# A change to a kernel

A Trainium2 kernel in Tile for eight cores. Each change is traced through the code before it is run; then its result is given, and at the end why.

## The inputs

From the reference program:

~~~python
kernel_name = 'mk_vit_tower_cls_d1_tok_img1024_r4_d35e48'
~~~

The reference program's inputs, by name, type and shape, before any split over the cores:

~~~text
x: bfloat16 [4, 512, 256, 4]
cls_tok: bfloat16 [1, 1, 256]
L0_tok_W0: bfloat16 [512, 256]
L0_tok_W1: bfloat16 [512, 256]
L0_tok_Wo: bfloat16 [256, 512]
L0_attn_Wq1: bfloat16 [256, 256]
L0_attn_Wq2: bfloat16 [256, 256]
L0_attn_Wk1: bfloat16 [256, 256]
L0_attn_Wk2: bfloat16 [256, 256]
L0_attn_Wv: bfloat16 [256, 512]
L0_attn_Wc: bfloat16 [512, 256]
L0_attn_lq1: bfloat16 [16, 16]
L0_attn_lk1: bfloat16 [16, 16]
L0_attn_lq2: bfloat16 [16, 16]
L0_attn_lk2: bfloat16 [16, 16]
L0_ffn_router_w: bfloat16 [64, 256]
L0_ffn_correction_bias: bfloat16 [64]
L0_ffn_up_w: bfloat16 [64, 256, 128]
L0_ffn_down_w: bfloat16 [64, 128, 256]
L0_ffn_shared_up_w: bfloat16 [256, 512]
L0_ffn_shared_down_w: bfloat16 [512, 256]
~~~

## The kernel

This version passes the check below. Parts that the changes do not touch are left out, as marked.

~~~python
import contextlib
import math
import ml_dtypes
import numpy as np
import concourse.bass as bass
import concourse.tile as tile
from concourse import mybir
BF = mybir.dt.bfloat16
F32 = mybir.dt.float32
ALU = mybir.AluOpType
ACTF = mybir.ActivationFunctionType
AX = mybir.AxisListType
LAMBDA_INIT = 0.8 - 0.6 * math.exp(-0.3 * (2 - 1))
LN_EPS = 1e-5
NEG = -1.0e30
BIGMASK = 3.0e38
SAFE = 40.0
BSCALE = 33.0
def input_shard_spec():
    return {"x": (("core_a", "core_b"), None, None, None)}
def _consts():
    ident = np.eye(128, dtype=np.float32)
# ... lines 23 to 34 left out
    st = np.concatenate([ident, aug, bdm.reshape(128, 256), eye32, hsel], axis=1)
    m1 = np.zeros((2, 128, 256), np.float32)
    mm = np.zeros((2, 128, 64), np.float32)
# ... lines 38 to 52 left out
    pt = np.concatenate([mm, m1], axis=2)
    rows = np.zeros((128, 129), np.float32)
# ... lines 55 to 58 left out
def kernel(tc, ins, outs):
    nc = tc.nc
    PE, ACT, DVE, POOL, SP = nc.tensor, nc.scalar, nc.vector, nc.gpsimd, nc.sync
    out = outs[0]
    mm = PE.matmul
# ... lines 64 to 69 left out
    with contextlib.ExitStack() as es:
        wp = es.enter_context(tc.sbuf_pool(name="wp", bufs=1))
        ps = es.enter_context(tc.psum_pool(name="ps", bufs=1))
        dr = es.enter_context(tc.tile_pool(name="dr", bufs=1, space=bass.MemoryType.DRAM))
        def PS(dtype=F32):
            return ps.tile([128, 2, 512 if dtype == F32 else 1024], dtype, tag="s", bufs=2, name="pss")
        def P1(shape, dtype=F32, tag="p", name="psx"):
            return ps.tile(shape, dtype, tag=tag, bufs=2 if tag == "p" else 1, name=name + tag)
        def W(shape, dtype, name, tag=None):
            return wp.tile(shape, dtype, name=name, tag=tag or name, bufs=1)
        stt = W([128, st_np.shape[1]], BF, "stt")
        ptt = W([128, pt_np.shape[2]], BF, "ptt")
        rows = W([128, 129], F32, "rows")
# ... lines 83 to 88 left out
        def xload(eng, H, o):
            p_ = par if o == 0 else 1 - par
            eng.dma_start(
                out=x_sb[:, 2 * H + o, :],
                in_=xv[bass.ds(p_, 1), 128 * H : 128 * H + 128, :].rearrange("o n f -> (o n) f"),
            )
# ... lines 95 to 138 left out
        ident = stt[:, 0:128]
# ... lines 140 to 152 left out
        wkp = W([128, 2, 8, 4, 32], BF, "wkp")
# ... lines 154 to 160 left out
        LI = 1.0 - LAMBDA_INIT
# ... lines 162 to 186 left out
        DVE.tensor_reduce(out=grm[:], in_=grs[:], axis=AX.X, op=ALU.max)
        pf = P1([1, 2, 128], BF, tag="m")
        for a in range(2):
            PE.transpose(out=pf[:, a, :], in_=grm[:, a : a + 1], identity=ident)
        fl = W([1, 2], F32, "fl")
        DVE.tensor_reduce(out=fl[:], in_=pf[:], axis=AX.X, op=ALU.max)
        fbb = W([1, 1], BF, "fbb")
        DVE.tensor_tensor(out=fbb[:], in0=fl[:, 0:1], in1=fl[:, 1:2], op=ALU.add)
        fli = W([1, 1], mybir.dt.int32, "fli")
        DVE.tensor_scalar(out=fli[:], in0=fbb[:], scalar1=SAFE / BSCALE, scalar2=None, op0=ALU.is_gt)
        pnb = P1([128, 1], tag="m")
        mm(out=pnb[:], lhsT=augr, rhs=fbb[:], start=True, stop=True)
        nb = W([128, 1], F32, "nb")
        DVE.tensor_copy(out=nb[:], in_=pnb[:])
# ... lines 201 to 203 left out
        w0t, w1t, xt = (wallt[:, i] for i in range(3))
        wot = W([128, 4, 256], BF, "wot")
        def ecopy(eng, o, i):
            if eng is ACT:
                ACT.copy(out=o, in_=i)
            else:
                DVE.tensor_copy(out=o, in_=i)
        xs = x_sb[:].rearrange("p j (d e) -> p j d e", e=4)
        pwt = PS(BF)[:].rearrange("p a (k t f) -> p a k t f", k=2, t=4)
        for a, wsrc in enumerate((w0, w1)):
            for kt in range(2):
                for t in range(4):
                    PE.transpose(out=pwt[:, a, kt, t, :], in_=wsrc[:, t, kt * 128 : kt * 128 + 128], identity=ident)
        for a in range(2):
            ACT.copy(out=wallt[:, a], in_=pwt[:, a].rearrange("p k t f -> p k (t f)"))
        def at(H, n, k=0):
            return slice(n * H + k, n * H + k + n) if isinstance(H, int) else bass.ds(n * H + k, n)
        def xtr(H):
            pt = P1([128, 2, 2, 128], BF)
            for o in range(2):
                for kt in range(2):
                    PE.transpose(out=pt[:, kt, o, :], in_=xs[:, slice(2 * H + o, 2 * H + o + 1) if isinstance(H, int) else bass.ds(2 * H + o, 1), kt * 128 : kt * 128 + 128, 0].rearrange("p o c -> p (o c)"), identity=ident)
            DVE.tensor_copy(out=xt[:, :, at(H, 256)], in_=pt[:].rearrange("p k j f -> p k (j f)"))
        hid = W([128, 4, 512], BF, "hid")
        grelu = W([128, 4, 512], BF, "grelu")
        def mlp(H):
            c = at(H, 256)
            for e2 in range(2):
                es_ = slice(2 * e2, 2 * e2 + 2)
                pgu = PS()[:].rearrange("p a (e c) -> p a e c", e=2)
                pg, pu = pgu[:, 0], pgu[:, 1]
                for w_, p_ in ((w0t, pg), (w1t, pu)):
                    for u in range(2):
                        et = 2 * e2 + u
                        for kt in range(2):
                            i_ = mm(out=p_[:, u, :], lhsT=w_[:, kt, et * 128 : et * 128 + 128], rhs=xt[:, kt, c], start=kt == 0, stop=kt == 1)
                            if u == 0 and kt == 0 and isinstance(H, int):
                                tc.keep_in_program_order(i_)
                ACT.activation(out=grelu[:, es_, c], in_=pg, func=ACTF.Relu)
                DVE.tensor_tensor(out=hid[:, es_, c], in0=pu, in1=grelu[:, es_, c], op=ALU.mult)
        def wotr():
            pt = P1([128, 4, 2, 128], BF)
            for et in range(4):
                for dt in range(2):
                    PE.transpose(out=pt[:, et, dt, :], in_=wo[:, dt, et * 128 : et * 128 + 128], identity=ident)
            for k, eng in enumerate((ACT, DVE)):
                ecopy(eng, wot[:, 2 * k : 2 * k + 2], pt[:, 2 * k : 2 * k + 2].rearrange("p e d f -> p e (d f)"))
        def rstd_from_var(dst, var, n, scale=1.0, bias=None):
            ACT.activation(out=dst, in_=var, func=ACTF.Ln, scale=scale, bias=(bias if bias is not None else eps_t)[0:n, :])
            ACT.activation(out=dst, in_=dst, func=ACTF.Exp, scale=-0.5)
        mhalf = W([128, 4], F32, "mhalf")
        POOL.memset(mhalf[:], -0.5)
        def rstd_pool(dst, var, n, eps):
            POOL.tensor_scalar(out=dst, in0=var, scalar1=eps, scalar2=None, op0=ALU.add)
            w_ = dst.shape[1]
            POOL.tensor_tensor(out=dst, in0=dst, in1=mhalf[0:n, 0:w_] if len(dst.shape) == 2 else mhalf[0:n, 0:w_].unsqueeze(2), op=ALU.pow)
        hnt = W([128, 2, 512], BF, "hnt")
        def lnh_a(H, x_=""):
            bn = W([128, 2, 6], F32, f"bn{x_ or H}")
            mv = W([128, 2, 2], F32, f"mv{x_ or H}")
            ph = P1([128, 2, 256])
            for o in range(2):
                for et in range(4):
                    hc = slice(256 * H + 128 * o, 256 * H + 128 * o + 128) if isinstance(H, int) else bass.ds(256 * H + 128 * o, 128)
                    mm(out=ph[:, o, :], lhsT=hid[:, et, hc], rhs=wot[:, et, :], start=et == 0, stop=et == 3)
                DVE.bn_stats(out=bn[:, o, :], in_=ph[:, o, :])
                DVE.bn_aggr(out=mv[:, o, :], in_=bn[:, o, :])
            return ph, mv
        def lnh_r(H, st, x_=""):
            ph, mv = st
            rs = W([128, 2, 1], F32, f"rs{x_ or H}")
            nb_ = W([128, 1], F32, f"nbb{x_ or H}")
            hn = wp.tile([128, 2, 256], BF, tag="hn", bufs=2, name="hnx")
            rstd_from_var(rs[:], mv[:, :, 1:2], 128)
            DVE.scalar_tensor_tensor(out=nb_[:], in0=mv[:, 1, 0:1], scalar=-1.0, in1=rs[:, 1, :], op0=ALU.mult, op1=ALU.mult)
            DVE.tensor_scalar(out=hn[:, 0, :], in0=ph[:, 0, :], scalar1=mv[:, 0, 0:1], scalar2=rs[:, 0, :], op0=ALU.subtract, op1=ALU.mult)
            ACT.activation(out=hn[:, 1, :], in_=ph[:, 1, :], func=ACTF.Identity, scale=rs[:, 1, :], bias=nb_[:])
            return hn
        def lnh_b(H, hn):
            pt = P1([128, 2, 2, 128], BF)
            for kt in range(2):
                for o in range(2):
                    PE.transpose(out=pt[:, kt, o, :], in_=hn[:, o, kt * 128 : kt * 128 + 128], identity=ident)
            for kt in range(2):
                ecopy(
                    (DVE, ACT)[kt],
                    hnt[:, kt, at(H, 256)].rearrange("p (a o i) -> p o a i", o=2, i=64),
                    pt[:, kt, :, :].rearrange("p o (a i) -> p o a i", i=64),
                )
        def lnh(H, x_=""):
            lnh_b(H, lnh_r(H, lnh_a(H, x_), x_))
        q2 = W([128, 8, 256], BF, "q2")
        hnt_own = hnt[:].rearrange("p k (j c) -> p k j c", c=128)[:, :, :, 0:64]
        def qproj(H, t4s=(0, 1)):
            for t4 in t4s:
                pq = P1([128, 4, 128])
                for u in range(4):
                    for kt in range(2):
                        mm(
                            out=pq[:, u, :].rearrange("p (j c) -> p j c", c=64),
                            lhsT=wqp[:, kt, 4 * t4 + u, :, :].rearrange("p a b -> p (a b)"),
                            rhs=hnt_own[:, kt, 2 * H : 2 * H + 2, :],
                            start=kt == 0,
                            stop=kt == 1,
                        )
                ts_ = slice(4 * t4, 4 * t4 + 4)
                o = q2[:, ts_, 128 * H : 128 * H + 128]
                DVE.scalar_tensor_tensor(out=o, in0=pq, scalar=0.25, in1=negm[:, ts_, 128 * H : 128 * H + 128], op0=ALU.mult, op1=ALU.add)
        def kproj(H, t4):
            pk2 = PS()[:].rearrange("p a (t c) -> p a t c", t=2)
            for a in range(2):
                pk = pk2[:, a]
                t0 = 4 * t4 + 2 * a
                for u in range(2):
                    for kt in range(2):
                        mm(
                            out=pk[:, u, :],
                            lhsT=wkp[:, kt, t0 + u, :, :].rearrange("p a b -> p (a b)"),
                            rhs=hnt[:, kt, 256 * H : 256 * H + 256],
                            start=kt == 0,
                            stop=kt == 1,
                        )
            for a in range(2):
                pk = pk2[:, a]
                t0 = 4 * t4 + 2 * a
                o = kt_sb[:, t0 : t0 + 2, 256 * H : 256 * H + 256]
                if a == 0:
                    ACT.activation(out=o, in_=pk, func=ACTF.Identity, bias=rows[:, 0:1])
                else:
                    DVE.tensor_scalar(out=o, in0=pk, scalar1=rows[:, 0:1], scalar2=None, op0=ALU.add)
        bnc = W([1, 6], F32, "bnc")
        mvc = W([1, 2], F32, "mvc")
        rsc = W([1, 1], F32, "rsc")
        hnc = W([1, 256], BF, "hnc")
        hnct = W([128, 2], BF, "hnct")
        bdk = W([128, 8, 32], BF, "bdk")
        def clskey():
            tc.keep_in_program_order(DVE.bn_stats(out=bnc[:], in_=cls[:]))
            DVE.bn_aggr(out=mvc[:], in_=bnc[:])
            rstd_from_var(rsc[:], mvc[:, 1:2], 1)
            DVE.tensor_scalar(out=hnc[:], in0=cls[:], scalar1=mvc[:, 0:1], scalar2=rsc[:], op0=ALU.subtract, op1=ALU.mult)
        def clskey_b(x_=""):
            pt = P1([128, 2, 2], BF, tag="m")
            for kt in range(2):
                PE.transpose(out=pt[:, kt, 0:1], in_=hnc[:, kt * 128 : kt * 128 + 128], identity=ident[0:1, 0:1])
            DVE.tensor_copy(out=hnct[:], in_=pt[:, :, 0])
            pkc = P1([128, 8], tag="m")
            for t in range(8):
                for kt in range(2):
                    mm(out=pkc[:, t : t + 1], lhsT=wkp[:, kt, t, :, :].rearrange("p a b -> p (a b)"), rhs=hnct[:, kt : kt + 1], start=kt == 0, stop=kt == 1)
            kcs = W([128, 8], F32, "kcs" + x_)
            DVE.tensor_scalar(out=kcs[:], in0=pkc[:], scalar1=rows[:, 0:1], scalar2=None, op0=ALU.add)
            DVE.tensor_tensor(
                out=bdk[:],
                in0=kcs[:].unsqueeze(2).broadcast_to([128, 8, 32]),
                in1=bdm.rearrange("p (t c) -> p t c", c=32),
                op=ALU.mult,
            )
        xtr(0)
        pz2 = PS()[:, 0]
        for _ in range(3):
            tc.keep_in_program_order(mm(out=pz2, lhsT=wz[:, 0:128], rhs=wz[:], start=True, stop=True))
        unsafe = nc.values_load(fli[0:1, 0:1], min_val=0, max_val=1)
        with tc.If(unsafe > 0):
# ... lines 368 to 378 left out
            with tc.For_i(0, 8) as t:
                pq = P1([128, 256])
                pk = P1([128, 512], tag="a")
                for kt in range(2):
                    wq_ = wqp[:, kt, bass.ds(t, 1), :, :].rearrange("p o a b -> p (o a b)")
                    mm(out=pq[:].rearrange("p (j c) -> p j c", c=64), lhsT=wq_, rhs=hnt_own[:, kt, :, :], start=kt == 0, stop=kt == 1)
                for kt in range(2):
                    wk_ = wkp[:, kt, bass.ds(t, 1), :, :].rearrange("p o a b -> p (o a b)")
                    mm(out=pk[:], lhsT=wk_, rhs=hnt[:, kt, :], start=kt == 0, stop=kt == 1)
                qf = W([128, 256], BF, "qf")
                kf = W([128, 512], BF, "kf", "xf")
                DVE.tensor_scalar(out=qf[:], in0=pq[:], scalar1=0.25, scalar2=None, op0=ALU.mult)
                ACT.copy(out=kf[:], in_=pk[:])
                for H in range(2):
                    psc = P1([128, 4], tag="m")
# ... lines 394 to 396 left out
                    for i in range(4):
                        p1 = P1([128, nk])
                        r_ = slice(32 * i, 32 * i + 32)
                        mm(out=p1[:], lhsT=qf[r_, H * 128 : H * 128 + 128], rhs=kf[r_, 0:nk], start=True, stop=False)
                        mm(out=p1[:, nk - 256 : nk], lhsT=ident, rhs=mask1, start=False, stop=True)
                        DVE.tensor_reduce(out=mx[:, H, bass.ds(4 * t + i, 1)], in_=p1[:], axis=AX.X, op=ALU.max)
            for H in range(2):
                DVE.tensor_tensor(out=mx[:, H, :], in0=mx[:, H, :], in1=scs[:, H, :], op=ALU.max)
                DVE.tensor_scalar(
                    out=maug[:, H, :, :, 16:17], in0=mx[:, H, :].rearrange("p (t i o) -> p t i o", i=4, o=1), scalar1=-1.0, scalar2=None, op0=ALU.mult
                )
            for t in range(8):
                pm = P1([128, 2, 128], BF)
                for H in range(2):
                    PE.transpose(out=pm[:, H, :], in_=maug[:, H, t, :, :].rearrange("p a b -> p (a b)"), identity=ident)
                DVE.tensor_copy(out=negm[:, t, :], in_=pm[:].rearrange("p a b -> p (a b)"))
        kt_sb = W([128, 8, 512], BF, "kt_sb", "kt8")
        mlp(0)
        wotr()
        xtr(1)
        rwt = W([128, 2, 64], BF, "rwt")
        def rwtr():
            ptw = P1([128, 2, 64], BF, tag="m")
            for kt in range(2):
                PE.transpose(out=ptw[:, kt, :], in_=rw[:, kt::2], identity=ident[0:64, 0:64])
            DVE.tensor_copy(out=rwt[:], in_=ptw[:])
        def psum_pool(dst, src, w, name):
            while w > 1:
                w //= 2
                o = dst if w == 1 else W([128, 2, 16, w], F32, f"{name}{w}", {16: "yt", 8: "h2"}.get(w, f"hs{w}"))[:]
                tc.keep_in_program_order(POOL.tensor_tensor(out=o, in0=src[:, :, :, 0:w], in1=src[:, :, :, w : 2 * w], op=ALU.add))
                src = o
        wv = W([128, 2, 512], BF, "wv")
        wvm = W([128, 2, 16], F32, "wvm")
        def vproj(H):
            pv = PS()
            for k in range(2):
                j = 2 * H + k
                for kt in range(2):
                    mm(out=pv[:, k, :], lhsT=hnt[:, kt, j * 128 : j * 128 + 128], rhs=wv[:, kt, :], start=kt == 0, stop=kt == 1)
            ACT.copy(out=va[:, 2 * H : 2 * H + 2, :, 0:32], in_=pv[:].rearrange("p k (h c) -> p k h c", c=32))
        lp = W([128, 2, 256], F32, "lp")
        ls = W([128, 2, 16], F32, "ls")
        le = W([128, 2, 16], F32, "le")
        nlam = W([128, 16], F32, "nlam")
        def lam():
            psum_pool(ls[:].unsqueeze(3), lp[:].rearrange("p s (h c) -> p s h c", c=16), 16, "lps")
            tc.keep_in_program_order(ACT.activation(out=le[:], in_=ls[:], func=ACTF.Exp))
            DVE.scalar_tensor_tensor(out=nlam[:], in0=le[:, 1, :], scalar=-LAMBDA_INIT, in1=le[:, 0, :], op0=ALU.add, op1=ALU.subtract)
        def clsval():
            pvc = P1([32, 512], tag="m")
            for kt in range(2):
                mm(out=pvc[:], lhsT=hnct[:, kt : kt + 1].broadcast_to([128, 32]), rhs=wv[:, kt, :], start=kt == 0, stop=kt == 1)
            vcs = W([32, 512], F32, "vcs", "wvn")
            ACT.copy(out=vcs[:], in_=pvc[:])
            for s in range(2):
                e_s = eye32.rearrange("p (h s) -> p h s", s=2)[:, :, s : s + 1]
                POOL.tensor_tensor(
                    out=bdv[0:32, :, s, 0:32],
                    in0=vcs[:].rearrange("p (h c) -> p h c", c=32),
                    in1=e_s.broadcast_to([32, 16, 32]),
                    op=ALU.mult,
                )
                POOL.tensor_copy(out=bdv[0:32, :, s, 32:33], in_=e_s)
        pT1s = [W([128, 2, 4, 512], BF, f"pTb{i}", tg) for i, tg in enumerate(("t8", "w8"))]
        for i in range(2):
            DVE.memset(pT1s[i][:, :, :, 0:64], 0.0)
        yt = W([128, 4, 258], BF, "yt")
        h2 = W([128, 3, 256], F32, "h2")
        bdv_f = bdv[:].rearrange("p h s c -> p (h s c)")
        pa = P1([128, 2, 256], tag="a")
        def clsscores(H):
            psc = P1([32, 128], tag="m")
            for t in range(8):
                mm(out=psc[:], lhsT=bdk[:, t, :], rhs=q2[:, t, 128 * H : 128 * H + 128], start=t == 0, stop=t == 7)
            ACT.activation(out=pct[0:32, 128 * H : 128 * H + 128], in_=psc[:], func=ACTF.Exp)
        def resid(H):
            for et in range(4):
                mm(
                    out=pa[:, H, :], lhsT=hid[:, et, H * 256 : H * 256 + 128], rhs=wot[:, et, :], start=(H == 0 and et == 0), stop=False, skip_group_check=True
                )
        def HT(n):
            H, tt = divmod(n, 4)
            return H, tt, (pT0s if H == 0 else pT1s)[tt % 2], 2 * H + 1
        def unit(n, k):
            H, tt, pT, nb_ = HT(n)
            nc_ = 64 + 128 * nb_
            s_ = PS()
            pr = k % 2
            us = (0, 1) if H == 0 else (k // 2,)
            off = 0
            for u in us:
                t = 2 * tt + u
                for j in (nb_,) + tuple(range(nb_)):
                    w_ = 64 if j == nb_ else 128
                    for e in range(2):
                        r_ = slice(32 * (2 * pr + e), 32 * (2 * pr + e) + 32)
                        mm(
                            out=s_[:, e, off : off + w_],
                            lhsT=kt_sb[r_, t, 128 * j : 128 * j + 128],
                            rhs=q2[r_, t, 128 * H + 128 - w_ : 128 * H + 128],
                            start=True,
                            stop=True,
                        )
                    off += w_
            if H == 0:
                ACT.activation(out=pT[:, 2 * pr : 2 * pr + 2, :, 64:256], in_=s_[:, :, 0 : 2 * nc_].rearrange("p s (t c) -> p s t c", t=2), func=ACTF.Exp)
            else:
                ACT.activation(out=pT[:, us[0], 2 * pr : 2 * pr + 2, 64:512], in_=s_[:, :, 0:nc_], func=ACTF.Exp)
        def mask(n, k, eng):
            H, tt, pT, nb_ = HT(n)
            if H == 0:
                dg = pT[:, 2 * k : 2 * k + 2].rearrange("p i t (g c) -> p (i t) g c", c=64)[:, :, 1:3, :]
            else:
                dg = pT[:, k].rearrange("p i (g c) -> p i g c", c=64)[:, :, 1::5, :]
            eng.tensor_tensor(out=dg, in0=dg, in1=mask01.unsqueeze(1).unsqueeze(1).broadcast_to([128, 4, 2, 64]), op=ALU.min)
        ST = [dict() for _ in range(8)]
        def pv(n):
            H, tt, pT, nb_ = HT(n)
            c = slice(128 * H, 128 * H + 128)
            ng = nb_ + 1
            py = P1([128, 2, 4, 33])
            ST[n]["py"] = py
            for u in range(2):
                t = 2 * tt + u
                mm(
                    out=py[:, u].rearrange("p s c -> p (s c)"), lhsT=pct[:, c], rhs=bdv_f[:, t * 132 : t * 132 + 132], start=u == 0, stop=False, skip_group_check=True
                )
            for u in range(2):
                for g in range(ng):
                    for i in range(4):
                        mm(
                            out=py[:, u, i, :],
                            lhsT=(pT[:, i, u] if H == 0 else pT[:, u, i])[:, 128 * ((g + 1) % ng) : 128 * ((g + 1) % ng) + 128],
                            rhs=va[:, g, 4 * tt + 2 * u + i // 2, :],
                            start=False,
                            stop=g == ng - 1,
                            skip_group_check=True,
                        )
        def comb(n):
            H, tt, pT, nb_ = HT(n)
            pyv = ST[n]["py"][:].rearrange("p t s c -> p (t s) c")
            rec = wp.tile([128, 8], F32, tag="rec", bufs=2, name="rec")
            DVE.reciprocal(out=rec[:], in_=pyv[:, :, 32])
            recv = rec[:].rearrange("p (h s) -> p h s", s=2)
            DVE.tensor_tensor(out=recv[:, :, 1], in0=recv[:, :, 1], in1=nlam[:, 4 * tt : 4 * tt + 4], op=ALU.mult)
            yn = wp.tile([128, 8, 32], F32, tag="yn", bufs=2, name="yn")
            DVE.tensor_tensor(out=yn[:], in0=pyv[:, :, 0:32], in1=rec[:].unsqueeze(2).broadcast_to([128, 8, 32]), op=ALU.mult)
            ynv = yn[:].rearrange("p (h s) c -> p h s c", s=2)
            y = wp.tile([128, 4, 32], F32, tag="ycur", bufs=3, name="ycur")
            DVE.tensor_tensor(out=y[:], in0=ynv[:, :, 0, :], in1=ynv[:, :, 1, :], op=ALU.add)
            sq = wp.tile([128, 4, 32], F32, tag="sq", bufs=2, name="sq")
            (DVE if n == 7 else POOL).tensor_tensor(out=sq[:], in0=y[:], in1=y[:], op=ALU.mult)
            ST[n]["y"], ST[n]["sq"] = y, sq
        def ssr(n):
            ss = wp.tile([128, 4], F32, tag="ss", bufs=3, name="ss")
            DVE.tensor_reduce(out=ss[:], in_=ST[n]["sq"][:], axis=AX.X, op=ALU.add)
            ST[n]["ss"] = ss
            if n < 7:
                rstd_pool(ss[:], ss[:], 128, 32.0 * LN_EPS)
        def ybf(n):
            ss, y = ST[n]["ss"], ST[n]["y"]
            if n == 7:
                rstd_from_var(ss[:], ss[:], 128, bias=epsh)
            yb = wp.tile([128, 4, 32], BF, tag="yb", bufs=3, name="yb")
            DVE.scalar_tensor_tensor(
                out=yb[:], in0=y[:], scalar=LI * math.sqrt(32.0), in1=ss[:].unsqueeze(2).broadcast_to([128, 4, 32]), op0=ALU.mult, op1=ALU.mult
            )
            ST[n]["yb"] = yb
        def trp(n):
            H, tt, pT, nb_ = HT(n)
            ptr = P1([128, 128], BF, tag="m")
            PE.transpose(out=ptr[:], in_=ST[n]["yb"][:].rearrange("p h c -> p (h c)"), identity=ident)
            DVE.tensor_copy(out=yt[:, tt, 128 * H : 128 * H + 128], in_=ptr[:])
        def wcm(n):
            H, tt, pT, nb_ = HT(n)
            mm(out=pa[:, H, :], lhsT=yt[:, tt, 128 * H : 128 * H + 128], rhs=wc[:, tt, :], start=False, stop=tt == 3, skip_group_check=True)
        cq = {}
        def clsq_a():
            pvt = P1([128, 4], tag="m")
            for ct in range(4):
                for kt in range(2):
                    mm(out=pvt[:, ct : ct + 1], lhsT=wv[:, kt, 128 * ct : 128 * ct + 128], rhs=hnct[:, kt : kt + 1], start=kt == 0, stop=kt == 1)
            nlt = W([128, 4, 4], F32, "nlt")
            DVE.tensor_tensor(
                out=nlt[:], in0=nlam[:].rearrange("p (a b) -> p a b", b=4), in1=hsel.unsqueeze(1).broadcast_to([128, 4, 4]), op=ALU.mult
            )
            ol = W([128, 4], F32, "ol")
            DVE.tensor_reduce(out=ol[:], in_=nlt[:], axis=AX.X, op=ALU.add)
            ycl = W([128, 4], F32, "ycl")
            DVE.scalar_tensor_tensor(out=ycl[:], in0=ol[:], scalar=1.0, in1=pvt[:], op0=ALU.add, op1=ALU.mult)
            sqc = W([128, 4], F32, "sqc")
            DVE.tensor_tensor(out=sqc[:], in0=ycl[:], in1=ycl[:], op=ALU.mult)
            cq["y"], cq["sq"] = ycl, sqc
        def clsq_b():
            ycl, sqc = cq["y"], cq["sq"]
            pvr = P1([128, 4], tag="m")
            mm(out=pvr[:], lhsT=ones32, rhs=sqc[:], start=True, stop=True)
            ssc = W([128, 4], F32, "ssc")
            rstd_from_var(ssc[:], pvr[:], 128)
            DVE.scalar_tensor_tensor(out=yt[:, :, 256:257], in0=ycl[:].unsqueeze(2), scalar=LI, in1=ssc[:].unsqueeze(2), op0=ALU.mult, op1=ALU.mult)
        def clsq_c():
            pc = P1([1, 256], tag="m")
            for ct in range(4):
                mm(out=pc[:], lhsT=yt[:, ct, 256:257], rhs=wc[:, ct, :], start=ct == 0, stop=ct == 3)
            DVE.tensor_tensor(out=h2[0:1, 2, :], in0=pc[:], in1=cls[:], op=ALU.add)
            ln2_a(2)
        NTS = (129, 128)
        xf = W([128, 3, 256], BF, "xf")
        xfts = [W([128, 2, 130], BF, f"xft{H}") for H in range(2)]
        def ln2_a(q):
            n = 128 if q < 2 else 1
            src = pa[:, q, :] if q < 2 else h2[0:1, 2, :]
            bn2 = W([128, 6], F32, f"bn2{q}")
            mv2 = W([128, 2], F32, f"mv2{q}")
            rs2 = W([128, 1], F32, f"rs2{q}")
            DVE.bn_stats(out=bn2[0:n, :], in_=src)
            DVE.bn_aggr(out=mv2[0:n, :], in_=bn2[0:n, :])
            rstd_from_var(rs2[0:n, :], mv2[0:n, 1:2], n)
            DVE.tensor_scalar(out=xf[0:n, q, :], in0=src, scalar1=mv2[0:n, 0:1], scalar2=rs2[0:n, :], op0=ALU.subtract, op1=ALU.mult)
        def ln2_b(H):
            pt = P1([128, 2, 130], BF, tag="m")
            for kt in range(2):
                PE.transpose(out=pt[:, kt, 0:128], in_=xf[:, H, kt::2], identity=ident)
                if H == 0:
                    PE.transpose(out=pt[:, kt, 128:129], in_=xf[0:1, 2, kt::2], identity=ident[0:1, 0:1])
            DVE.tensor_copy(out=xfts[H][:, :, 0 : NTS[H]], in_=pt[:, :, 0 : NTS[H]])
            ACT.copy(out=h2[:, H, :], in_=pa[:, H, :])
        BIG = -3.0e38
        cbss = [None, None]
        def route(H):
            nq = 2 - H
            xft = xfts[H]
            def lvl(shape, name, dtype=F32):
                return W(shape, dtype, f"{name}_{H}", "rt_" + name)
            ns = [128, 1][:nq]
            ee = lvl([128, nq, 64], "ee")
# ... lines 634 to 646 left out
            G = 8 * nq
# ... lines 648 to 672 left out
            DVE.tensor_tensor(
                out=msk[:].rearrange("p q (g e) -> p q g e", e=8),
                in0=sfc[:].rearrange("p q (g e) -> p q g e", e=8),
                in1=gm[:].unsqueeze(3).broadcast_to([128, nq, 8, 8]),
                op=ALU.mult,
            )
            yield
# ... lines 680 to 682 left out
            DVE.tensor_tensor(out=sel[:], in0=mr[:], in1=msk[:], op=ALU.not_equal)
            DVE.tensor_tensor(out=cw[:], in0=sel[:], in1=sc[:], op=ALU.mult)
            DVE.tensor_reduce(out=den[:, 0:nq], in_=cw[:], axis=AX.X, op=ALU.add)
            DVE.tensor_scalar(out=den[:, 0:nq], in0=den[:, 0:nq], scalar1=1e-20, scalar2=1.0 / 2.5, op0=ALU.add, op1=ALU.mult)
            DVE.reciprocal(out=den[:, 0:nq], in_=den[:, 0:nq])
            DVE.tensor_tensor(out=cbf[:], in0=cw[:], in1=den[:, 0:nq].unsqueeze(2).broadcast_to([128, nq, 64]), op=ALU.mult)
            ct_ps = P1([64, 130], BF, tag="m")
            for q in range(nq):
                n = ns[q]
                PE.transpose(out=ct_ps[:, q * 128 : q * 128 + n], in_=cbf[0:n, q, :], identity=ident[0:n, 0:n])
            ctb = lvl([64, 130], "ctb", BF)
            NT = NTS[H]
            DVE.tensor_copy(out=ctb[:, 0:NT], in_=ct_ps[:, 0:NT])
            cdr = dr.tile([64, NT], BF, name=f"cdr{H}")
            SP.dma_start(out=cdr[:], in_=ctb[:, 0:NT])
            cbs = []
            for g in range(4):
                cbg = wp.tile([128, 16, NT], BF, tag=("grelu", "wqp", "negm", "wkp")[g], bufs=1, name=f"cbg{H}")
# ... lines 701 to 705 left out
            cbss[H] = cbs
        psum_pool(wvm[:].unsqueeze(3), wvn[:].rearrange("p t (h c) -> p t h c", c=32), 32, "wvs")
        POOL.tensor_scalar(out=wvm[:], in0=wvm[:], scalar1=1.0 / 32, scalar2=None, op0=ALU.mult)
        for kt in range(2):
            POOL.tensor_tensor(
                out=wv[:, kt, :].rearrange("p (h c) -> p h c", c=32),
                in0=wvn[:, kt, :].rearrange("p (h c) -> p h c", c=32),
                in1=wvm[:, kt, :].unsqueeze(2).broadcast_to([128, 16, 32]),
                op=ALU.subtract,
            )
        POOL.tensor_tensor(out=lp[:, 0, :], in0=lam_in[:, 0, :], in1=lam_in[:, 1, :], op=ALU.mult)
        POOL.tensor_tensor(out=lp[:, 1, :], in0=lam_in[:, 2, :], in1=lam_in[:, 3, :], op=ALU.mult)
        def rplace(H, places):
            m = []
            for tg, n in places:
                t_ = W([128, n, 130 - 2 * H], BF, f"r{H}{tg}", tg)
                m += [(t_, k) for k in range(n)]
            return m
        rmap = [None, None]
        rmap[0] = rplace(0, (("pTa0", 12), ("pTa1", 12), ("t8", 24), ("w8", 20)))
        rmap[1] = rplace(1, (("qbd", 56), ("wallt", 12)))
        GU = (3, 4)
        def ups(H, g):
            NT = NTS[H]
            w_ = GU[H]
            e0 = 2 * w_ * g
            pu = PS()
            n = min(2 * w_, 68 - e0)
            for u in range(n):
                e = e0 + u
                for kt in range(2):
                    l = su[:, kt, e * 128 : e * 128 + 128] if e < 4 else wu[:, e - 4, kt * 128 : kt * 128 + 128]
                    c_ = NT * (u % w_)
                    mm(out=pu[:, u // w_, c_ : c_ + NT], lhsT=l, rhs=xfts[H][:, kt, 0:NT], start=kt == 0, stop=kt == 1)
            t_, k = rmap[H][e0]
            if n == 2 * w_:
                o = t_[:, k : k + n, 0:NT].rearrange("p (a u) c -> p a u c", a=2)
                ACT.activation(out=o, in_=pu[:, :, 0 : w_ * NT].rearrange("p a (u c) -> p a u c", c=NT), func=ACTF.Relu)
            else:
                assert n <= w_
                ACT.activation(out=t_[:, k : k + n, 0:NT], in_=pu[:, 0, 0 : n * NT].rearrange("p (u c) -> p u c", c=NT), func=ACTF.Relu)
        clskey()
        st0 = lnh_a(0)
        hn0 = lnh_r(0, st0)
        mlp(1)
        clskey_b()
        lnh_b(0, hn0)
        rwtr()
        ET = mybir.EngineType
        with tc.manual_schedule(engines={ET.PE, ET.Activation, ET.DVE, ET.Pool}):
            qproj(0, (0,))
            kproj(0, 0)
            qproj(0, (1,))
            unit(0, 0)
            st1 = lnh_a(1)
            unit(0, 1)
            clsval()
            kproj(0, 1)
            vproj(0)
            hn1 = lnh_r(1, st1)
            mask(0, 0, DVE)
            mask(0, 1, DVE)
            unit(1, 0)
            clsscores(0)
            lam()
            resid(0)
            unit(1, 1)
            lnh_b(1, hn1)
            pv(0)
            mask(1, 0, DVE)
            comb(0)
            mask(1, 1, DVE)
            clsq_a()
            qproj(1, (0, 1))
            ssr(0)
            for n in (2, 3):
                unit(n, 0)
                pv(n - 1)
                ybf(n - 2)
                unit(n, 1)
                mask(n, 0, DVE)
                comb(n - 1)
                trp(n - 2)
                mask(n, 1, DVE)
                ssr(n - 1)
                kproj(1, n - 2)
                wcm(n - 2)
                if n == 2:
                    clsq_b()
                else:
                    clsscores(1)
                    resid(1)
                    vproj(1)
            rt = None
            unit(4, 0)
            for n in (4, 5, 6, 7):
                unit(n, 1)
                if n > 4:
                    mask(n - 1, 1, DVE)
                pv(n - 1)
                if n != 5:
                    ybf(n - 2)
                unit(n, 2)
                comb(n - 1)
                if n != 5:
                    trp(n - 2)
                mask(n, 0, DVE)
                unit(n, 3)
                if n != 5:
                    wcm(n - 2)
                ssr(n - 1)
                if n == 4:
                    clsq_c()
                    ybf(3)
                    trp(3)
                elif n == 5:
                    ln2_a(0)
                elif n == 6:
                    ln2_b(0)
                    rt = route(0)
                    next(rt)
                else:
                    next(rt)
                if n < 7:
                    unit(n + 1, 0)
                if n == 4:
                    wcm(3)
            mask(7, 1, DVE)
            pv(7)
            ybf(6)
            comb(7)
            trp(6)
            ups(0, 0)
            ssr(7)
            ybf(7)
            wcm(6)
            ups(0, 1)
            trp(7)
            next(rt)
            ups(0, 2)
            wcm(7)
            for _ in rt:
                pass
            ln2_a(1)
            ups(0, 3)
            ups(0, 4)
            ln2_b(1)
        pos = [P1([128, 2, 130], tag="p", name="po") for _ in range(2)]
        def downs(H, g, cbs):
            NT = NTS[H]
            t_, k_ = rmap[H][4 * g]
            r = t_[:, k_ : k_ + 4, 0:NT]
            hh = wp.tile([128, 4, 130], BF, tag="hh", bufs=4, name="hh")
            if g == 0:
                DVE.tensor_tensor(out=hh[:, :, 0:NT], in0=r, in1=r, op=ALU.mult)
            else:
                k = 4 * g - 4
                tt = wp.tile([128, 4, 130], BF, tag="tt", bufs=2, name="tt")
                DVE.tensor_tensor(out=tt[:, :, 0:NT], in0=r, in1=cbs[k // 16][:, k % 16 : k % 16 + 4, :], op=ALU.mult)
                DVE.tensor_tensor(out=hh[:, :, 0:NT], in0=tt[:, :, 0:NT], in1=r, op=ALU.mult)
            for u in range(4):
                e = 4 * g + u
# ... lines 868 to 872 left out
        def tail(H):
            NT = NTS[H]
            ot = W([128, 2, 130], BF, f"ot{H}")
            ACT.copy(out=ot[:, :, 0:NT], in_=pos[H][:, :, 0:NT])
            fin = W([128, 256], BF, f"fin{H}")
            pt = P1([128, 2, 128], BF, tag="m")
            for dt in range(2):
                PE.transpose(out=pt[:, dt, :], in_=ot[:, dt, 0:128], identity=ident)
            DVE.tensor_tensor(out=fin[:], in0=pt[:].rearrange("p d f -> p (d f)"), in1=h2[:, H, :], op=ALU.add)
            with tc.collective(replica_groups=[list(range(8))], shared_outs=[every[:, H]], sems=1) as cc:
                (recv,) = cc.sems
# ... lines 884 to 888 left out
            if H == 0:
                finc = W([1, 256], BF, "finc")
                ptc = P1([1, 2, 128], BF, tag="m")
                for dt in range(2):
                    PE.transpose(out=ptc[:, dt, :], in_=ot[:, dt, 128:129], identity=ident)
                DVE.tensor_tensor(out=finc[:], in0=ptc[:].rearrange("p d f -> p (d f)"), in1=h2[0:1, 2, :], op=ALU.add)
                SP.dma_start(out=out[:, 0, :], in_=finc[:].unsqueeze(1).broadcast_to([1, 4, 256]))
        cb0 = cbss[0]
        for _ in route(1):
# ... lines 898 to 913 left out
~~~

## The check

Each version is built for the chip and then run in the instruction-level simulator with its race detector on. The run must end, and the outputs must be finite and agree with the reference within bounds. A version can fail by a data race, a semaphore race, a deadlock, NaN or inf, wrong values, a read of memory that it has not written, or a refusal by the build. The simulator fills memory that was never written with NaN and refuses most reads of bytes that still belong to an earlier tile. Tile gives a tile its slot at its first write; tiles of one tag take their slots in the order in which the code first writes them, while other ready work may be reordered; a deadlock over slots is found when the kernel is built.

## Change 1, to the kernel above

~~~diff
--- before.py
+++ after.py
@@ -259,37 +259,36 @@
             POOL.tensor_tensor(out=dst, in0=dst, in1=mhalf[0:n, 0:w_] if len(dst.shape) == 2 else mhalf[0:n, 0:w_].unsqueeze(2), op=ALU.pow)
         hnt = W([128, 2, 512], BF, "hnt")
         def lnh_a(H, x_=""):
-            bn = W([128, 2, 6], F32, f"bn{x_ or H}")
-            mv = W([128, 2, 2], F32, f"mv{x_ or H}")
-            ph = P1([128, 2, 256])
+            st = []
             for o in range(2):
+                bn = W([128, 6], F32, f"bn{x_ or H}{o}")
+                mv = W([128, 2], F32, f"mv{x_ or H}{o}")
+                ph = P1([128, 256])
                 for et in range(4):
                     hc = slice(256 * H + 128 * o, 256 * H + 128 * o + 128) if isinstance(H, int) else bass.ds(256 * H + 128 * o, 128)
-                    mm(out=ph[:, o, :], lhsT=hid[:, et, hc], rhs=wot[:, et, :], start=et == 0, stop=et == 3)
-                DVE.bn_stats(out=bn[:, o, :], in_=ph[:, o, :])
-                DVE.bn_aggr(out=mv[:, o, :], in_=bn[:, o, :])
-            return ph, mv
+                    mm(out=ph[:], lhsT=hid[:, et, hc], rhs=wot[:, et, :], start=et == 0, stop=et == 3)
+                DVE.bn_stats(out=bn[:], in_=ph[:])
+                DVE.bn_aggr(out=mv[:], in_=bn[:])
+                st.append((ph, mv))
+            return st
         def lnh_r(H, st, x_=""):
-            ph, mv = st
-            rs = W([128, 2, 1], F32, f"rs{x_ or H}")
+            hn = wp.tile([128, 2, 256], BF, tag="hn", bufs=2, name="hnx")
+            rss = [W([128, 1], F32, f"rs{x_ or H}{o}") for o in range(2)]
             nb_ = W([128, 1], F32, f"nbb{x_ or H}")
-            hn = wp.tile([128, 2, 256], BF, tag="hn", bufs=2, name="hnx")
-            rstd_from_var(rs[:], mv[:, :, 1:2], 128)
-            DVE.scalar_tensor_tensor(out=nb_[:], in0=mv[:, 1, 0:1], scalar=-1.0, in1=rs[:, 1, :], op0=ALU.mult, op1=ALU.mult)
-            DVE.tensor_scalar(out=hn[:, 0, :], in0=ph[:, 0, :], scalar1=mv[:, 0, 0:1], scalar2=rs[:, 0, :], op0=ALU.subtract, op1=ALU.mult)
-            ACT.activation(out=hn[:, 1, :], in_=ph[:, 1, :], func=ACTF.Identity, scale=rs[:, 1, :], bias=nb_[:])
+            for o in range(2):
+                rstd_from_var(rss[o][:], st[o][1][:, 1:2], 128)
+            (ph0, mv0), (ph1, mv1) = st
+            DVE.tensor_scalar(out=hn[:, 0, :], in0=ph0[:], scalar1=mv0[:, 0:1], scalar2=rss[0][:], op0=ALU.subtract, op1=ALU.mult)
+            DVE.scalar_tensor_tensor(out=nb_[:], in0=mv1[:, 0:1], scalar=-1.0, in1=rss[1][:], op0=ALU.mult, op1=ALU.mult)
+            ACT.activation(out=hn[:, 1, :], in_=ph1[:], func=ACTF.Identity, scale=rss[1][:], bias=nb_[:])
             return hn
         def lnh_b(H, hn):
-            pt = P1([128, 2, 2, 128], BF)
-            for kt in range(2):
-                for o in range(2):
-                    PE.transpose(out=pt[:, kt, o, :], in_=hn[:, o, kt * 128 : kt * 128 + 128], identity=ident)
-            for kt in range(2):
-                ecopy(
-                    (DVE, ACT)[kt],
-                    hnt[:, kt, at(H, 256)].rearrange("p (a o i) -> p o a i", o=2, i=64),
-                    pt[:, kt, :, :].rearrange("p o (a i) -> p o a i", i=64),
-                )
+            ho = hnt[:, :, at(H, 256)].rearrange("p k (a o i) -> p k o a i", o=2, i=64)
+            for o in range(2):
+                pt = P1([128, 2, 128], BF)
+                for kt in range(2):
+                    PE.transpose(out=pt[:, kt, :], in_=hn[:, o, kt * 128 : kt * 128 + 128], identity=ident)
+                ecopy((DVE, ACT)[o], ho[:, :, o], pt[:].rearrange("p k (a i) -> p k a i", i=64))
         def lnh(H, x_=""):
             lnh_b(H, lnh_r(H, lnh_a(H, x_), x_))
         q2 = W([128, 8, 256], BF, "q2")
@@ -309,28 +308,23 @@
                 ts_ = slice(4 * t4, 4 * t4 + 4)
                 o = q2[:, ts_, 128 * H : 128 * H + 128]
                 DVE.scalar_tensor_tensor(out=o, in0=pq, scalar=0.25, in1=negm[:, ts_, 128 * H : 128 * H + 128], op0=ALU.mult, op1=ALU.add)
-        def kproj(H, t4):
-            pk2 = PS()[:].rearrange("p a (t c) -> p a t c", t=2)
-            for a in range(2):
-                pk = pk2[:, a]
-                t0 = 4 * t4 + 2 * a
+        def kproj(H, *t2s):
+            for t2 in t2s:
+                pk = P1([128, 2, 256])
                 for u in range(2):
                     for kt in range(2):
                         mm(
                             out=pk[:, u, :],
-                            lhsT=wkp[:, kt, t0 + u, :, :].rearrange("p a b -> p (a b)"),
+                            lhsT=wkp[:, kt, 2 * t2 + u, :, :].rearrange("p a b -> p (a b)"),
                             rhs=hnt[:, kt, 256 * H : 256 * H + 256],
                             start=kt == 0,
                             stop=kt == 1,
                         )
-            for a in range(2):
-                pk = pk2[:, a]
-                t0 = 4 * t4 + 2 * a
-                o = kt_sb[:, t0 : t0 + 2, 256 * H : 256 * H + 256]
-                if a == 0:
-                    ACT.activation(out=o, in_=pk, func=ACTF.Identity, bias=rows[:, 0:1])
+                o = kt_sb[:, 2 * t2 : 2 * t2 + 2, 256 * H : 256 * H + 256]
+                if t2 % 2 == 0:
+                    ACT.activation(out=o, in_=pk[:], func=ACTF.Identity, bias=rows[:, 0:1])
                 else:
-                    DVE.tensor_scalar(out=o, in0=pk, scalar1=rows[:, 0:1], scalar2=None, op0=ALU.add)
+                    DVE.tensor_scalar(out=o, in0=pk[:], scalar1=rows[:, 0:1], scalar2=None, op0=ALU.add)
         bnc = W([1, 6], F32, "bnc")
         mvc = W([1, 2], F32, "mvc")
         rsc = W([1, 1], F32, "rsc")
@@ -440,7 +434,6 @@
         le = W([128, 2, 16], F32, "le")
         nlam = W([128, 16], F32, "nlam")
         def lam():
-            psum_pool(ls[:].unsqueeze(3), lp[:].rearrange("p s (h c) -> p s h c", c=16), 16, "lps")
             tc.keep_in_program_order(ACT.activation(out=le[:], in_=ls[:], func=ACTF.Exp))
             DVE.scalar_tensor_tensor(out=nlam[:], in0=le[:, 1, :], scalar=-LAMBDA_INIT, in1=le[:, 0, :], op0=ALU.add, op1=ALU.subtract)
         def clsval():
@@ -552,11 +545,11 @@
             ss = wp.tile([128, 4], F32, tag="ss", bufs=3, name="ss")
             DVE.tensor_reduce(out=ss[:], in_=ST[n]["sq"][:], axis=AX.X, op=ALU.add)
             ST[n]["ss"] = ss
-            if n < 7:
+            if 4 <= n < 7:
                 rstd_pool(ss[:], ss[:], 128, 32.0 * LN_EPS)
         def ybf(n):
             ss, y = ST[n]["ss"], ST[n]["y"]
-            if n == 7:
+            if not 4 <= n < 7:
                 rstd_from_var(ss[:], ss[:], 128, bias=epsh)
             yb = wp.tile([128, 4, 32], BF, tag="yb", bufs=3, name="yb")
             DVE.scalar_tensor_tensor(
@@ -744,6 +737,7 @@
             else:
                 assert n <= w_
                 ACT.activation(out=t_[:, k : k + n, 0:NT], in_=pu[:, 0, 0 : n * NT].rearrange("p (u c) -> p u c", c=NT), func=ACTF.Relu)
+        psum_pool(ls[:].unsqueeze(3), lp[:].rearrange("p s (h c) -> p s h c", c=16), 16, "lps")
         clskey()
         st0 = lnh_a(0)
         hn0 = lnh_r(0, st0)
@@ -754,70 +748,67 @@
         ET = mybir.EngineType
         with tc.manual_schedule(engines={ET.PE, ET.Activation, ET.DVE, ET.Pool}):
             qproj(0, (0,))
-            kproj(0, 0)
+            kproj(0, 0, 1)
+            unit(0, 0)
             qproj(0, (1,))
-            unit(0, 0)
             st1 = lnh_a(1)
+            lam()
             unit(0, 1)
             clsval()
-            kproj(0, 1)
+            unit(1, 0)
+            mask(0, 0, DVE)
+            hn1 = lnh_r(1, st1)
             vproj(0)
-            hn1 = lnh_r(1, st1)
-            mask(0, 0, DVE)
+            clsscores(0)
             mask(0, 1, DVE)
-            unit(1, 0)
-            clsscores(0)
-            lam()
-            resid(0)
             unit(1, 1)
             lnh_b(1, hn1)
+            kproj(0, 2)
             pv(0)
             mask(1, 0, DVE)
+            kproj(0, 3)
             comb(0)
             mask(1, 1, DVE)
             clsq_a()
-            qproj(1, (0, 1))
+            qproj(1, (0,))
             ssr(0)
             for n in (2, 3):
                 unit(n, 0)
                 pv(n - 1)
-                ybf(n - 2)
                 unit(n, 1)
                 mask(n, 0, DVE)
                 comb(n - 1)
+                ybf(n - 2)
+                mask(n, 1, DVE)
+                kproj(1, n - 2)
+                ssr(n - 1)
                 trp(n - 2)
-                mask(n, 1, DVE)
-                ssr(n - 1)
-                kproj(1, n - 2)
-                wcm(n - 2)
                 if n == 2:
                     clsq_b()
+                    resid(0)
+                    qproj(1, (1,))
                 else:
                     clsscores(1)
-                    resid(1)
                     vproj(1)
-            rt = None
+                wcm(n - 2)
             unit(4, 0)
             for n in (4, 5, 6, 7):
                 unit(n, 1)
                 if n > 4:
                     mask(n - 1, 1, DVE)
                 pv(n - 1)
-                if n != 5:
-                    ybf(n - 2)
+                ybf(n - 2)
                 unit(n, 2)
+                trp(n - 2)
                 comb(n - 1)
-                if n != 5:
-                    trp(n - 2)
                 mask(n, 0, DVE)
+                wcm(n - 2)
                 unit(n, 3)
-                if n != 5:
-                    wcm(n - 2)
                 ssr(n - 1)
                 if n == 4:
+                    resid(1)
                     clsq_c()
-                    ybf(3)
-                    trp(3)
+                    kproj(1, 2, 3)
                 elif n == 5:
                     ln2_a(0)
                 elif n == 6:
@@ -828,8 +819,6 @@
                     next(rt)
                 if n < 7:
                     unit(n + 1, 0)
-                if n == 4:
-                    wcm(3)
             mask(7, 1, DVE)
             pv(7)
             ybf(6)
~~~

### Trace

1. Hunks in order.
- `lnh_a`: one [128,2,256] F32 tile of tag "p" becomes two [128,256] tiles; `bn`, `mv` are split per `o`.
- `lnh_r`: takes a list of pairs; `rs` is split in two.
- `lnh_b`: one "p" tile becomes two, one per `o`; each copy now covers both `kt`.
- `kproj(H, *t2s)`: moves from tag "s" to "p", one tile per pair of `t`.
- `lam`: its `psum_pool` call moves before `clskey()`.
- `ssr`/`ybf`: for n in 0..3 the reciprocal root moves from POOL to ACT.
- Manual schedule: new order of `kproj`, `qproj`, `lam`, `resid`, `ybf`, `trp`, `wcm`.

2. PSUM total. Tag "s": 2 buffers of 2×512×4 = 4096 bytes, so 4 banks. Tag "p": 2 buffers of at most 2048 bytes, 2 banks. "m" and "a" take 1 each. The sum is 8, and no new tile exceeds a bank: [128,2,256] F32 is 2048 bytes. Nothing grows here.

3. Does `lnh_a` with two live tiles starve tag "p"? For H=1, tile o=0 takes one slot and o=1 the other; both are held until `lnh_r(1, st1)` reads `ph0` on DVE and `ph1` on ACT. Between them the code issues `lam()` (no PSUM), `unit(0, 1)` (tag "s"), `clsval()` (tag "m"), `unit(1, 0)` (tag "s") and `mask(0, 0, DVE)`. No "p" tile is asked for. For H=0, `lnh_a(0)` and `lnh_r(0, st0)` are adjacent, and the next "p" tiles are those of `lnh_b(0, hn0)`, which need `hn0` anyway. `mlp(1)` uses "s", `clskey_b` and `rwtr` use "m". No cycle.

4. "p" through the rest of the manual order. `qproj` 1, `kproj(0,0,1)` 2, `qproj` 1, each drained inside its own function. `lnh_b(1)` takes A, B and copies both out. `kproj(0,2)` takes A, `pv(0)` takes B, and `kproj(0,3)` comes before `comb(0)`, so it needs A again: A was drained by the ACT copy of t2=2. `comb(0)` frees B; `qproj(1,(0,))` follows. Trip n=2: `pv(1)`, then `comb(1)`, then `kproj(1,0)` and `qproj(1,(1,))`. Trip n=4: `pv(3)`, `comb(3)`, then `kproj(1,2,3)`. Trip n=7: `pv(6)`, `comb(6)` only. At each request every holder's last reader stands earlier in program order.

5. Does `lnh_b` put values in the same places? Before: hnt[kt, (a,o,i)] = pt[kt,o,(a,i)]. Now `ho` is "p k (a o i) -> p k o a i", `ho[:, :, o]` is [128,2,2,64], and `pt[:].rearrange("p k (a i) -> p k a i", i=64)` is [128,2,2,64]. With o=1, a=1, i=0 both name column 192. The same values land. The operands have three free dimensions, as the earlier copies could have. PSUM is read by DVE for o=0 and ACT for o=1, in separate banks.

6. `lnh_r` operands: `mv0[:, 0:1]` and `rss[0][:]` are F32 [128,1], sharing a dtype as the Trainium skill requires of two pointer scalars. `nb_` is −mean1·rstd1, written before the ACT Identity reads it. Names: "rs00".."rs11", "bn00".."bn11" do not meet "rs20", "bn20" of `ln2_a`. The suffix passed in the fallback is in left-out lines; its `lnh` signature is unchanged. The split costs some tens of bytes per instance at 32-byte padding; the space total cannot be formed.

7. `kproj`: t0 was 4·t4 + 2·a; now 2·t2, with t2 = 2·t4 + a, and the ACT/DVE parity matches. Within one bank, u=0 runs start to stop before u=1 starts. The second start clears bits, not data, as the Trainium skill states, and the columns are disjoint. Sums hold.

8. Who writes `kt_sb` and `q2` before each unit? unit(0), t=0,1, and unit(1), t=2,3: `kproj(0,0,1)` gives t=0..3 and `qproj(0,(0,))` gives t=0..3. unit(2), t=4,5: `kproj(0,2)` and `qproj(0,(1,))`. unit(3), t=6,7: `kproj(0,3)`, before the loop. unit(4), t=0,1 over 512 columns: `kproj(1,0)` in trip 2. unit(5), t=2,3: `kproj(1,1)` in trip 3. unit(6), unit(7): `kproj(1,2,3)` in trip 4, while unit(6,0) ends trip 5. `q2` for H=1, t=4..7: `qproj(1,(1,))` in trip 2, before `clsscores(1)` in trip 3, which reads all eight. `clsscores(0)` follows `qproj(0,(1,))`. Every read has its writer.

9. Is `lam` early still fed? `ls` comes from `lp`, and both `POOL.tensor_tensor(out=lp...` lines precede the moved `psum_pool`. The scratch tags: lps8 on "h2" follows wvs8; lps4 and lps2 follow wvs4 and wvs2; `h2` and `yt` are first written later, by `clsq_c` and `trp(0)`. Slot order is as before. None of these POOL operations waits on a later one. `nlam` precedes `comb(0)` and `clsq_a()`.

10. The `pa` bank: does any `wcm` precede its `resid`? Trip 2: `resid(0)` in the branch, then `wcm(0)`. Its first matmul has start true, clearing the whole bank. `resid(1)` in trip 4 has start False on columns 256..511, whose bits are clear, so its et=0 overwrites and the rest add. `wcm(4)` comes in trip 6. Trip 5: `trp(3)`, `wcm(3)`, `unit(5,3)`, `ssr(4)`, `ln2_a(0)`; all four tt of H=0 are in. Tile orders same-bank accesses of PE, DVE and ACT.

11. Does later `resid(1)` or `kproj` read a reused slot? `cbg` takes "grelu", "wqp", "negm", "wkp" from `route(0)`, called in trip 6; the last users of wqp/negm are in trip 2 and of wkp in trip 4. `hid` and `wot` are in none of the printed reuse lists.

12. Root on ACT for n<4: `ybf` calls `rstd_from_var(ss[:], ss[:], 128, bias=epsh)`, the form the kernel uses for n=7; the scaling must equal that of `32.0 * LN_EPS` there too. `ss` of n=0 comes from `ssr(0)` before the loop, n=3 from trip 4, read in trip 5. Exactly one of the two conditions holds for every n. "ycur": at `comb(n-1)` at most y(n-2) is also live, 2 of 3 buffers; "ss", "yb" likewise, and "sq" is reduced right after.

13. Tag "m": `clsval`, `clsscores`, `clsq_a`, `trp`, `clsq_b`, `clsq_c`, `ln2_b` and `route` each drain their tiles inside the function, so the single slot is free at each request in the manual order. `pv(0)` finds `pct` from `clsscores(0)`, `va` from `vproj(0)`, `bdv` from `clsval()`, and masks (0,0), (0,1). `pv(4)` in trip 5 follows `clsscores(1)` and `vproj(1)`. These too are fed.

14. Weighing. No fault was found. The riskiest new access is the pair of "p" tiles held by `lnh_a(1)` across five calls; it is closed by `hn1 = lnh_r(1, st1)` coming before `lnh_b(1, hn1)`, with no "p" request between. What remains is the unseen SBUF total and the fallback's left-out lines. The forecast is a pass.

Verdict before the run: it passes the check (chance of passing: 88 in 100).

### Result

The version passed the check.

## Why change 1 passed

A near version deadlocked:

~~~text
concourse.bass_interp.DeadlockException: Deadlock detected!
Tile every_1713 (needed by I-2237, InstRemoteDMABroadcastHostgenTriggerAnt from kernel.py::871) is waiting for a slot of tag 'kt8' of pool 'wp' (bufs=1); all of that tag's slots are held by kt_sb_521.
Tile psxp_761 (needed by I-762, InstMatmult from kernel.py::301) is waiting for a slot of tag 'p' of pool 'ps' (bufs=2); all of that tag's slots are held by psxp_733, psxp_742.
If the tiles on a line above must be live at the same time, raise bufs= for their tag or give some of them another tag.
[cut]
~~~

From that version to this one:

~~~diff
--- before.py
+++ after.py
@@ -434,5 +434,4 @@
         le = W([128, 2, 16], F32, "le")
         nlam = W([128, 16], F32, "nlam")
-        psum_pool(ls[:].unsqueeze(3), lp[:].rearrange("p s (h c) -> p s h c", c=16), 16, "lps")
         def lam():
             tc.keep_in_program_order(ACT.activation(out=le[:], in_=ls[:], func=ACTF.Exp))
@@ -739,4 +738,5 @@
                 assert n <= w_
                 ACT.activation(out=t_[:, k : k + n, 0:NT], in_=pu[:, 0, 0 : n * NT].rearrange("p (u c) -> p u c", c=NT), func=ACTF.Relu)
+        psum_pool(ls[:].unsqueeze(3), lp[:].rearrange("p s (h c) -> p s h c", c=16), 16, "lps")
         clskey()
         st0 = lnh_a(0)
@@ -751,8 +751,8 @@
             kproj(0, 0, 1)
             unit(0, 0)
+            qproj(0, (1,))
             st1 = lnh_a(1)
             lam()
             unit(0, 1)
-            qproj(0, (1,))
             clsval()
             unit(1, 0)
~~~

The tightest place is tag "p", which has `bufs=2`. In the changed `lnh_a` each `o` takes its own `ph = P1([128, 256])`, so `st1 = lnh_a(1)` fills both slots. They stay filled until `lnh_r(1, st1)` reads `ph0` on DVE and `ph1` on ACT. Inside `tc.manual_schedule`, PE, ACT and DVE keep the written order, so no "p" tile may be requested between those two calls if, on their engines, the readers of `ph0` and `ph1` stand behind work that needs the requested tile.

In this version `qproj(0, (1,))` stands before `st1 = lnh_a(1)`. The calls in between use tag "s" (`unit`), tag "m" (`clsval`) or no PSUM tile (`lam`, `mask`).

The near version placed `qproj(0, (1,))` after `unit(0, 1)`, inside that span. Its `pq = P1([128, 4, 128])` is `psxp_761`: the message names line 301, and the hunk header that puts `ts_ = slice(4 * t4, 4 * t4 + 4)` at line 308 puts `mm(` of `qproj` at 301. The holders `psxp_733` and `psxp_742` are the two `ph` tiles of `lnh_a(1)`, the only "p" tiles at that point whose last readers stand further on. PE stops at that matmul. DVE must run `qproj`'s `scalar_tensor_tensor` before `lnh_r`'s reads, and ACT must run `unit(1, 0)`'s Exp, whose matmuls also sit behind the stopped one. Neither slot is released.

The diff also moves the call `psum_pool(ls[:].unsqueeze(3), ...)`. In the near version it stood before both `POOL.tensor_tensor(out=lp...` lines, so it read `lp` ahead of its writes. That is a separate fault: the call asks for no "p" tile, and the printed lines of the message do not report it.

The `kt8` line likely follows from this: later `unit` reads of `kt_sb` cannot run.

The deciding rule, two slots held until their last reader, comes from the code and the message.

On a chip. No chip run of this version is shown, and a pass in the simulator leaves that open.

The trace in hindsight. The forecast was right. Step 3 decided it: it counted both "p" tiles of `lnh_a(1)` as held and listed the five calls before `lnh_r(1, st1)`, none of which requests a "p" tile. Step 4 covered the later requests, including `kproj(0, 3)` between `pv(0)` and `comb(0)`.

One sentence of step 4 is too wide: "At each request every holder's last reader stands earlier in program order". At `kproj(0, 3)` the `py` of `pv(0)` is still held, and its reader `comb(0)` stands later; the request is safe because the other slot is free. 

Steps 6 and 12 left three points to unprinted lines: the SBUF total, the fallback's `lnh` calls and the value of `epsh`. The pass settles that the build found room and accepted the fallback's slots, and that `epsh` gives values within the bounds. Whether the fallback's arm was executed is not shown.

To carry over. When one PSUM tile is split into several that together fill a tag's slots, list every request for that tag between their first write and their last reader in the manual engine order. A single request in that span closes a cycle if, on their engines, the readers stand behind work that needs the requested tile.
